# A change to a kernel

A Trainium2 kernel in raw Bass. Each change is traced through the code before it is run; then its result is given, and at the end why.

## The inputs

From the reference program:

~~~python
kernel_name = 'mk_adj_preln_d1_adj_r2_de90ef'
_drawn_inputs = setup_inputs
def setup_inputs(seed: int=0):
    np.random.seed(seed)
    _w = jnp.asarray
    def _rec_inputs():
        import jax
        import jax.numpy as jnp
        _gk = jax.random.key(seed)
        x = -0.0005207 + 1.001 * jax.random.normal(jax.random.fold_in(_gk, 1), (4096, 256), jnp.float32)
        _w = (1.0 + jnp.arange(4096, dtype=jnp.float32)) ** (-0.5)
        _w = _w / _w.mean()
        _pij = jnp.clip(0.000488281 * _w[:, None] * _w[None, :], 0.0, 1.0)
        _a = jax.random.uniform(jax.random.fold_in(_gk, 2), (4096, 4096)) < _pij
        _a = jnp.logical_or(_a, jnp.eye(4096, dtype=bool))
        _af = _a.astype(jnp.float32)
        _af = _af * jax.random.uniform(jax.random.fold_in(_gk, 3), (4096, 4096), jnp.float32, 0.05, 1)
        adj = _af
        return (x, adj)
    x, adj = _rec_inputs()
    def _L0_gnn_setup():
        import jax, jax.numpy as jnp
        import numpy as np
        N, D_IN, D_ATTN, STEPS, P_NUC, TAU = (2048, 256, 64, 2, 0.9, 1.0)
        LN_EPS = 1e-05
        def _xavier(key, shape):
            fan_in, fan_out = (shape[-2], shape[-1])
            lim = np.sqrt(6.0 / (fan_in + fan_out))
            return jax.random.uniform(key, shape, jnp.float32, -lim, lim)
        def _adj_from_feats(Xa, W1, W2, W3):
            Q = Xa @ W1
            K = Xa @ W3
            logits = Q @ W2 @ K.T / TAU
            idx = jnp.argsort(-logits, axis=1)
            vals = jnp.take_along_axis(logits, idx, axis=1)
            csum = jnp.cumsum(jax.nn.softmax(vals, axis=1), axis=1)
            k_i = jnp.sum(csum < P_NUC, axis=1) + 1
            ranks = jnp.arange(logits.shape[1])[None, :]
            keep_sorted = ranks < k_i[:, None]
            inv = jnp.argsort(idx, axis=1)
            keep = jnp.take_along_axis(keep_sorted, inv, axis=1)
            masked = jnp.where(keep, logits, -jnp.inf)
            return jax.nn.softmax(masked, axis=1)
        key = jax.random.key(seed)
        ks = jax.random.split(key, 9)
        return {'X': jax.random.normal(ks[0], (N, D_IN), jnp.float32), 'S': jax.random.uniform(ks[1], (N, N), jnp.float32), 'W1': _xavier(ks[2], (D_IN, D_ATTN)), 'W2': _xavier(ks[3], (D_ATTN, D_ATTN)), 'W3': _xavier(ks[4], (D_IN, D_ATTN)), 'U1': _xavier(ks[5], (STEPS, D_IN, D_IN)), 'U2': _xavier(ks[6], (STEPS, D_IN, D_IN)), 'U3': _xavier(ks[7], (STEPS, D_IN, D_IN)), 'gamma': jnp.ones((D_IN,), jnp.float32), 'beta': jnp.zeros((D_IN,), jnp.float32)}
    _L0_gnn_all = _L0_gnn_setup()
    _L0_gnn_in = {k: v for k, v in _L0_gnn_all.items() if k in ('W1', 'W2', 'W3', 'U1', 'U2', 'U3', 'gamma', 'beta')}
    del _L0_gnn_all
    return {'x': x, 'adj': adj, 'L0_gnn_W1': _L0_gnn_in['W1'], 'L0_gnn_W2': _L0_gnn_in['W2'], 'L0_gnn_W3': _L0_gnn_in['W3'], 'L0_gnn_U1': _L0_gnn_in['U1'], 'L0_gnn_U2': _L0_gnn_in['U2'], 'L0_gnn_U3': _L0_gnn_in['U3'], 'L0_gnn_gamma': _L0_gnn_in['gamma'], 'L0_gnn_beta': _L0_gnn_in['beta']}
def setup_inputs(seed=0):
    import zlib
    import numpy as np
    out = dict(_drawn_inputs(seed))
    spreads = {'L0_gnn_gamma': (1.0, 0.2), 'L0_gnn_beta': (0.0, 0.1)}
    factors = {}
    for name, (base, spread) in spreads.items():
        noise = np.random.default_rng([zlib.crc32(name.encode()), seed]).standard_normal(out[name].shape)
        drawn = base * np.exp(spread * noise) if base else spread * noise
        out[name] = jnp.asarray(drawn.astype(out[name].dtype))
    for name, factor in factors.items():
        out[name] = (out[name] * factor).astype(out[name].dtype)
    return out
~~~

## The kernel

This version passes the check below. Parts that the changes do not touch are left out, as marked.

~~~python
import math
import numpy as np
import concourse.bass as bass
from concourse import mybir
from contextlib import ExitStack
F32 = mybir.dt.float32
F32R = mybir.dt.float32r
BF16 = mybir.dt.bfloat16
U16 = mybir.dt.uint16
U32 = mybir.dt.uint32
ALU = mybir.AluOpType
ACT = mybir.ActivationFunctionType
AX_X = mybir.AxisListType.X
P = 128
N = 4096
D = 256
DC = D // P
DA = 64
T = N // P
LW = 1024
LCH = N // LW
BANK = 512
TB = 4
NTB = T // TB
UB = 6 * DC // TB
ROOM = 0.05
PIECE = 4
NPIECE = T // PIECE
RING = 4
GROUP = 4
NGROUP = T // GROUP
P_NUC = 0.9
EPS = 1e-5
PARTS = 4
BUFS = 3
BODY = (T - 5) // BUFS
POINTS = (2, 3)
AIMS = ((12.0, 14.0), (16.0, 16.0, 16.0, 18.0))
ROUNDS_OF_8 = (4, 6)
NSEG = 16
SEG = N // NSEG
PAD = 8
NEAR = 0.6
QUANTILE = 2.5632
DENSITY = 0.1755
FLOOR = 2.5e-4
AIM = 3.0
FADE = 0.7
EDGE = 0.02
ROUND_PASSES = 4
ROUNDS = 44
TOP = 1.0001
FAR = 1e5
SLACK = 4e-6
class Chain:
    def __init__(self, eng, sem):
        self.eng, self.sem, self.base, self.k = eng, sem, 0, 0
    def __call__(self, ins):
        self.mark(ins)
        self.wait()
    def mark(self, ins):
        ins.then_inc(self.sem, 1)
        self.k += 1
    def wait(self):
        self.eng.wait_ge(self.sem, self.base + self.k)
def build(nc, x, adj_t, W1, W2, W3, U1, U2, U3, gamma, beta, out):
    ctx = ExitStack()
    with ctx:
        def sb(name, shape, dt=F32):
            return ctx.enter_context(nc.sbuf_tensor(name, shape, dt))
        def ps(name, shape):
            return ctx.enter_context(nc.psum_tensor(name, shape, F32))
        def sem(name):
            return ctx.enter_context(nc.semaphore(name))
        h_dram = nc.dram_tensor("h_dram", [P, T, D], F32).ap()
        xa_dram = nc.dram_tensor("xa_dram", [T, P, D], F32).ap()
        q_dram = nc.dram_tensor("q_dram", [2, T, P, 2, P], F32).ap()
        nodes = sb("nodes", [P, T, D + 1])
        big = sb("big", [P, T, 2 * D])
        k_stack = sb("k_stack", [P, N], F32R)
        q_tile = sb("q_tile", [P, BUFS, 2, P], F32R)
        probs = sb("probs", [P, BUFS, N])
        dump = sb("dump", [P, N], mybir.dt.int8)
        adj_ring = sb("adj_ring", [P, RING, PIECE, P])
        scratch = sb("scratch", [P, NSEG * (SEG + PAD)])
        window = scratch[:, :].rearrange("p (k n) -> p k n", k=NSEG)
        tied = scratch[:, 0:N // 2].bitcast(BF16)
        rank = scratch[:, N // 2:N].bitcast(U16)
        xt = sb("xt", [P, 2, BANK])
        stage = sb("stage", [P, 6 * D])
        shared = sb("shared", [P, 4 * P])
        w3d = shared[:, 0:2 * P].rearrange("p (c n) -> p c n", c=DC)
        w1 = shared[:, 2 * P:3 * P].rearrange("p (c n) -> p c n", c=DC)
        w2d = shared[0:DA, 3 * P:4 * P]
        t1 = stage[0:DA, 4 * D:6 * D]
        q_parts = probs[:, 0:2, :]
        groups = [scratch[:, k * GROUP * D:(k + 1) * GROUP * D] for k in range(2)]
        u_all = sb("u_all", [P, 6, DC, D])
        ident = sb("ident", [P, P])
        gam = sb("gam", [P, D])
        bet = sb("bet", [P, D])
        xa_out = sb("xa_out", [P, 2, D])
        h_in = y_t = xa_out[:, 0, :]
        x_in = xa_out[:, 1, :]
        bn = sb("bn", [P, 6])
        ln_a = sb("ln_a", [P, T])
        rinv = sb("rinv", [P, T])
        cinv = sb("cinv", [P, T])
        ln_b, ln_c = rinv, cinv
        x_stats = stage[:, 0:6 * T].rearrange("p (t k) -> p t k", k=6)
        x_mean = stage[:, 6 * T:7 * T]
        small = sb("small", [P, 39])
        dbg = sb("dbg", [P, 10])
        part_min = sb("part_min", [P, BUFS, LCH])
        negmax = small[:, 4:7]
        rkept = small[:, 10:13]
        target = small[:, 13:14]
        thr = small[:, 14:15]
        negthr = small[:, 15:16]
        above = small[:, 16:17]
        limit = small[:, 17:18]
        kept = small[:, 18:19]
        numer = small[:, 19:20]
        ratio = small[:, 20:21]
        gap = small[:, 21:23]
        below = small[:, 23:24]
        upper = small[:, 24:25]
        way, least, most, slack = (small[:, k:k + 1] for k in (25, 32, 33, 34))
        cut, spare, floor, tie_count = (small[:, k:k + 1] for k in (35, 36, 37, 38))
        fin = small[:, 26:32]
        lo = sb("lo", [P, 2])
        hi = sb("hi", [P, 2])
        new = sb("new", [P, 3])
        reaches = sb("reaches", [P, 2], U32)
        misses = sb("misses", [P, 2], U32)
        sums = sb("sums", [P, BUFS, 2])
        points = sb("points", [P, BUFS, 3])
        minus = sb("minus", [P, 3])
        relus = sb("relus", [P, BUFS, 3])
        signs = sb("signs", [P, BUFS, 3])
        guess = sb("guess", [P, 16])
        fixed = sb("fixed", [P, 7])
        ends = sb("ends", [P, 4, 4])
        at_points = sb("at_points", [P, 3, 3])
        cand = shared[:, 0:8 * NSEG]
        cand_left = shared[:, P:P + 8 * NSEG]
        best = shared[:, 2 * P:2 * P + 8 * max(ROUNDS_OF_8)]
        best_sum = shared[:, 2 * P + 48:2 * P + 48 + 8 * max(ROUNDS_OF_8)]
        best_ok = cand_left
        cand_tied = shared[:, 3 * P:3 * P + 4 * NSEG].bitcast(BF16)
        cand_rank = shared[:, 3 * P + 64:3 * P + 64 + 4 * NSEG].bitcast(BF16)
        flag = sb("flag", [P, 32])
        flag_t = sb("flag_t", [P, 32])
        pad = sb("pad", [P, 2])
        flag_q = sb("flag_q", [P, 4])
        flag_i = sb("flag_i", [P, 1], mybir.dt.int32)
        logits = ps("logits", [P, 2, LW])
        tr = ps("tr", [P, 2, BANK])
        acc = ps("acc", [P, 2, D])
        sx = ps("sx", [P, BANK])
        x_loaded = [sem(f"x_loaded{k}") for k in range(PARTS)]
        w_loaded = sem("w_loaded")
        consts = sem("consts")
        var_ready = sem("var_ready")
        std_ready = sem("std_ready")
        affine_ready = sem("affine_ready")
        h_ready = sem("h_ready")
        h_stored = sem("h_stored")
        staged = sem("staged")
        p_tr_full = sem("p_tr_full")
        p_xt_ready = sem("p_xt_ready")
        t1_full = sem("t1_full")
        k_full = sem("k_full")
        t1_ready = sem("t1_ready")
        q_full = sem("q_full")
        kq_hi = sem("kq_hi")
        kq_done = sem("kq_done")
        q_stored = sem("q_stored")
        q_loaded = [sem(f"q_loaded{b}") for b in range(BUFS)]
        logits_full = sem("logits_full")
        logits_free = sem("logits_free")
        negmax_ready = sem("negmax_ready")
        exp_done = sem("exp_done")
# ... lines 184 to 212 left out
        def loads(u, s):
            return len(range(u % BUFS, T, BUFS)) * s
        def searched(t, s):
            return t + T * s
        def batches(t, s):
            return t * (NTB + UB) + T * NTB if s else t * NTB
        def batch_free(k):
            return k - 1 if k >= 2 else 0
        def at(t):
            return bass.ds(t, 1)
        @block.sync
        def _(sp):
# ... lines 225 to 227 left out
            def load_projections():
                sp.dma_start(w1[:, :, :], W1.rearrange("(c p) n -> p c n", p=P)).then_inc(w_loaded, 16)
                for half in range(2):
                    cols = slice(half * DA, (half + 1) * DA)
                    sp.dma_start(w3d[:, :, cols], W3.rearrange("(c p) n -> p c n", p=P)).then_inc(w_loaded, 16)
                    sp.dma_start(w2d[:, cols], W2).then_inc(w_loaded, 16)
            load_projections()
            for s in range(2):
                for j, U in enumerate((U1, U2, U3)):
                    sp.dma_start(u_all[:, 3 * s + j, :, :],
                                 U[s, :, :].rearrange("(c p) n -> p c n", p=P)).then_inc(w_loaded, 16)
# ... lines 239 to 249 left out
                def load_q(u, b):
                    sp.dma_start(q_tile[:, b, :, :].bitcast(F32), q_dram[s, at(u), :, :, :]).then_inc(q_loaded[b], 16)
                def load_adj(t, pieces):
                    for k in pieces:
                        n = t * NPIECE + (T * s * NPIECE + k)
                        if not isinstance(t, int) or n >= RING:
                            sp.wait_ge(adj_used, n + (1 - RING))
                            if s == 0:
                                sp.wait_ge(cols_added, n + (1 - RING))
                        sp.dma_start(adj_ring[:, k % RING, :, :],
                                     adj_t[at(t), :, k * PIECE:(k + 1) * PIECE, :]).then_inc(adj_loaded[k % RING], 16)
                def finish_rows(t):
                    if not isinstance(t, int) or t > 0:
                        sp.wait_ge(o_ready, t)
                        sp.dma_start(out[bass.ds(t * P - P, P), :], x_in).then_inc(o_stored, 16)
                        sp.wait_ge(o_stored, t * 16)
                    sp.dma_start(h_in.rearrange("p (a d) -> p a d", a=1), h_dram[:, at(t), :]).then_inc(hx_loaded, 16)
                    sp.dma_start(x_in, x[bass.ds(t * P, P), :]).then_inc(hx_loaded, 16)
                def tile(t, b, last=False):
                    if not last:
                        sp.wait_ge(logits_full, t * LCH + (T * s * LCH + LCH))
                        load_q(t + 3, b)
                    load_adj(t, range(RING))
                    if s == 1 and not (isinstance(t, int) and t == 0):
                        finish_rows(t - 1)
                    load_adj(t, range(RING, NPIECE))
# ... lines 276 to 310 left out
                def copy_group(g, b):
                    if s == 0:
                        pool.wait_ge(h_ready, g * GROUP + GROUP)
                    if not isinstance(g, int) or g >= 2:
                        pool.wait_ge(p_tr_full, g * 2 + (2 * NGROUP * s - 2))
                    pool.tensor_copy(groups[b].rearrange("p (j d) -> p j d", d=D),
                                     nodes[:, bass.ds(g * GROUP, GROUP), 0:D]).then_inc(staged, 1)
# ... lines 318 to 322 left out
                def add_columns(t, pieces):
                    for k in pieces:
                        pool.wait_ge(adj_loaded[k % RING], t * (16 * NPIECE // RING) + 16 * (k // RING + 1))
                        cols = big[:, k * PIECE:(k + 1) * PIECE, D:D + P]
                        pool.tensor_tensor(out=cols, in0=cols, in1=adj_ring[:, k % RING, :, :],
                                           op=ALU.add).then_inc(cols_added, 1)
                        pool.wait_ge(cols_added, t * NPIECE + (k + 1))
                if s == 0:
                    def tile(t):
                        add_columns(t, range(NPIECE))
                else:
                    pool.wait_ge(big_ready, T)
                    def tile(t):
                        if not isinstance(t, int) or t > 0:
                            pool.wait_ge(xt_used, batches(t, s))
                        pool.tensor_copy(stage[:, 0:2 * D].rearrange("p (a d) -> p a d", a=1), big[:, at(t), :]).then_inc(copied, 1)
                        pool.tensor_copy(stage[:, 2 * D:3 * D].rearrange("p (a d) -> p a d", a=1), nodes[:, at(t), 0:D]).then_inc(copied, 1)
# ... lines 340 to 343 left out
        def _(act):
# ... lines 345 to 351 left out
            for s in range(2):
                def transposed(g):
                    for c in range(DC):
                        act.wait_ge(p_tr_full, g * 2 + (2 * NGROUP * s + c + 1))
                        act.activation(xt[:, c, :], tr[:, c, :], ACT.Copy).then_inc(p_xt_ready, 1)
                def project(g, last=False):
                    act.wait_ge(t1_full, g + (NGROUP * s + 1))
                    act.activation(t1, logits[0:DA, 0, BANK:2 * BANK], ACT.Copy).then_inc(t1_ready, 1)
                    act.wait_ge(k_full, g + (NGROUP * s + 1))
                    act.activation(k_stack[:, bass.ds(g * BANK, BANK)], logits[:, 0, 0:BANK], ACT.Copy).then_inc(kq_hi, 1)
                    if not last:
                        transposed(g + 1)
                    act.wait_ge(q_full, g + (NGROUP * s + 1))
                    act.activation(q_parts[:, 0, bass.ds(g * BANK, BANK)].bitcast(F32R), logits[:, 1, 0:BANK],
                                   ACT.Copy).then_inc(kq_hi, 1)
# ... lines 367 to 370 left out
                def search_pass(t, b, k):
# ... lines 372 to 384 left out
                    elif k == 1:
# ... lines 386 to 396 left out
                        q.mark(act.activation(point0, spread, ACT.Identity, scale=2.0, bias=lead))
                        q(act.activation(points[:, b, 0:1], spread, ACT.Exp, scale=2.0, bias=lead))
                        q.mark(act.activation(minus[:, 0:1], points[:, b, 0:1], ACT.Copy, scale=-1.0))
                        q.mark(act.activation(next1, root, ACT.Identity, scale=-2 * P_NUC / DENSITY, bias=point0))
                        q(act.activation(next2, root, ACT.Identity, scale=-4 * P_NUC / DENSITY, bias=point0))
                    elif k % 2 == 0:
                        act.wait_ge(passes_done, done)
                        act.activation(dump[:, :], probs[:, b, :], ACT.Relu, bias=minus[:, e:e + 1],
                                       accum_out=relus[:, b, e:e + 1]).then_inc(passes_done, 1)
                    else:
                        act.wait_ge(passes_done, done)
                        act.activation(dump[:, :], probs[:, b, :], ACT.Sign, bias=minus[:, e:e + 1],
                                       accum_out=signs[:, b, e:e + 1]).then_inc(passes_done, 1)
                        if e < 2:
                            log_next = (next1, next2)[e]
                            act.wait_ge(passes_done, done + 1)
                            q(act.activation(left, signs[:, b, e:e + 1], ACT.Identity, scale=0.5, bias=fixed[:, 2 + e + 3 * s:3 + e + 3 * s]))
                            q(act.activation(gain, left, ACT.Identity, scale=points[:, b, e:e + 1], bias=relus[:, b, e:e + 1]))
                            if e == 0:
                                q.mark(act.activation(next2, gain, ACT.Identity, scale=rate, bias=next2))
                            q(act.activation(left, gain, ACT.Identity, scale=rate, bias=log_next))
                            q(act.activation(left, left, ACT.Relu, scale=-1.0, bias=fixed[:, 4:5]))
                            q(act.activation(points[:, b, e + 1:e + 2], left, ACT.Exp, scale=-1.0, bias=fixed[:, 4:5]))
                            q.mark(act.activation(minus[:, e + 1:e + 2], points[:, b, e + 1:e + 2], ACT.Copy, scale=-1.0))
                        if e == POINTS[s] - 1:
                            if e < 2:
# ... lines 423 to 428 left out
                def to_sbuf(t, k):
                    act.wait_ge(tr_full, batches(t, s) + (k + 1))
                    act.wait_ge(xt_used, batches(t, s) + batch_free(k))
                    act.activation(xt[:, k % 2, :], tr[:, k % 2, :], ACT.Copy).then_inc(xt_ready, 1)
                def inverse_std(t):
                    act.wait_ge(var2_ready, t + 1)
                    act.activation(fin[:, 1:2], fin[:, 0:1], ACT.Ln).then_inc(log_done, 1)
                    act.wait_ge(log_done, t + 1)
                    act.activation(fin[:, 2:3], fin[:, 1:2], ACT.Exp, scale=-0.5).then_inc(rstd_ready, 1)
# ... lines 438 to 481 left out
                def transpose_group(g, b):
                    pe.wait_ge(staged, g + (NGROUP * s + 1))
                    if not isinstance(g, int) or g > 0:
                        pe.wait_ge(p_xt_ready, g * 2 + NGROUP * s * 2)
                    for c in range(DC):
                        for j in range(GROUP):
                            ins = nc.tensor.transpose(tr[:, c, j * P:(j + 1) * P],
                                                      groups[b][:, j * D + c * P:j * D + (c + 1) * P], ident[:, :])
                        ins.then_inc(p_tr_full, 1)
# ... lines 491 to 514 left out
                def logit_rows(t, b, nth, parts=range(LCH)):
                    pe.wait_ge(q_loaded[b], nth * 16 + loads(b, s) * 16)
                    for k in parts:
                        n = t * LCH + (T * s * LCH + k)
                        if not isinstance(t, int) or n >= 2:
                            pe.wait_ge(logits_free, n - 1)
                        for j in range(LW // BANK):
                            cols = slice(k * LW + j * BANK, k * LW + (j + 1) * BANK)
                            o = logits[:, k % 2, j * BANK:(j + 1) * BANK]
                            nc.tensor.matmul(o, q_tile[:, b, 0, :], k_stack[:, cols], start=True, stop=False)
                            ins = nc.tensor.matmul(o, q_tile[:, b, 1, :], k_stack[:, cols], start=False, stop=True)
                        ins.then_inc(logits_full, 1)
                def adj_piece(t, k):
                    if k == 0:
                        pe.wait_ge(sx_read, t + T * s)
                    width = D + 1 if s == 0 else 2 * D
                    src = nodes if s == 0 else big
                    pe.wait_ge(adj_loaded[k % RING],
                               t * (16 * NPIECE // RING) + (T * s * NPIECE // RING + k // RING + 1) * 16)
                    for c in range(PIECE):
                        ch = k * PIECE + c
                        ins = nc.tensor.matmul(sx[:, 0:width], adj_ring[:, k % RING, c, :], src[:, ch, 0:width],
                                               start=ch == 0, stop=ch == T - 1)
                    ins.then_inc(adj_used, 1)
                def batch(t, k, block_of):
                    pe.wait_ge(xt_ready, batches(t, s) + batch_free(k))
                    for j in range(TB):
                        ins = nc.tensor.transpose(tr[:, k % 2, j * P:(j + 1) * P], block_of(k, j), ident[:, :])
                    ins.then_inc(tr_full, 1)
                def attend(t, b, logits_of=None):
                    def block_of(k, j):
                        return probs[:, b, (k * TB + j) * P:(k * TB + j + 1) * P]
                    pe.wait_ge(masked, t + (T * s + 1))
                    batch(t, 0, block_of)
                    if not isinstance(t, int) or t + s > 0:
                        pe.wait_ge(xa_ready, t + T * s)
                    if s and not (isinstance(t, int) and t == 0):
                        pe.wait_ge(y_read, t)
                    for k in range(NTB):
                        if k + 1 < NTB:
                            batch(t, k + 1, block_of)
                        adj_piece(t, k)
                        pe.wait_ge(xt_ready, batches(t, s) + (k + 1))
                        for j in range(TB):
                            ch = k * TB + j
                            ins = nc.tensor.matmul(acc[:, 0, :], xt[:, k % 2, j * P:(j + 1) * P], nodes[:, ch, 0:D],
                                                   start=ch == 0, stop=ch == T - 1)
                        ins.then_inc(xt_used, 1)
                        if logits_of is not None and k in (NTB // 2, NTB - 2):
                            half = (k - NTB // 2) // (NTB // 2 - 2) * 2
                            logit_rows(t + 3, b, logits_of, range(half, half + 2))
                def u_products(t):
                    def block_of(k, j):
                        n = (k - NTB) * TB + j
                        return stage[:, n * P:(n + 1) * P]
                    pe.wait_ge(copied, t * 2 + 2)
                    pe.wait_ge(sx_read, t + (T + 1))
                    pe.wait_ge(xa_ready, t + (T + 1))
                    batch(t, NTB, block_of)
                    for k in range(NTB, NTB + UB):
                        if k + 1 < NTB + UB:
                            batch(t, k + 1, block_of)
                        pe.wait_ge(xt_ready, batches(t, s) + (k + 1))
                        for j in range(TB):
                            n = (k - NTB) * TB + j
                            ins = nc.tensor.matmul(acc[:, 1, :], xt[:, k % 2, j * P:(j + 1) * P],
                                                   u_all[:, n // DC, n % DC, :], start=n == 0, stop=n == UB * TB - 1)
                        ins.then_inc(xt_used, 1)
                def tile(t, b, nth):
                    left = T - t if isinstance(t, int) else T
                    attend(t, b, nth + 1 if left > 3 else None)
                    if s:
                        u_products(t)
                logit_rows(0, 0, 1)
                logit_rows(1, 1, 1)
                logit_rows(2, 2, 1)
                tile(0, 0, 1)
                tile(1, 1, 1)
                with pe.Fori(0, BODY) as i:
                    for k in range(2, BUFS + 2):
                        tile(i * BUFS + k, k % BUFS, i + (k // BUFS + 1))
                for t in range(T - 3, T):
                    tile(t, t % BUFS, t // BUFS + 1)
        @block.vector
        def _(dve):
            v = nc.vector
            seq = Chain(dve, dve_seq)
            def carry_wait():
                v.tensor_copy(pad[:, 1:2], pad[:, 0:1])
            def variance(mean, var, half, stat):
                v.tensor_tensor(mean, stat(1), stat(4), ALU.add)
                v.tensor_tensor(half, stat(1), stat(4), ALU.subtract)
                seq(v.tensor_tensor(var, stat(2), stat(5), ALU.add))
                v.tensor_scalar(mean, mean, 0.5, None, ALU.mult)
                v.tensor_scalar(var, var, 1.0 / D, EPS, ALU.mult, ALU.add)
                seq(v.scalar_tensor_tensor(out=half, in0=half, scalar=0.25, in1=half, op0=ALU.mult, op1=ALU.mult))
                return v.tensor_tensor(var, var, half, ALU.add)
            v.memset(flag[:, :], 0.0)
            v.memset(dbg[:, :], 0.0)
            v.memset(ends[:, 1, :], TOP)
            v.memset(fixed[:, 0:1], FLOOR)
            v.memset(fixed[:, 4:5], TOP / 2 - 0.5)
            v.memset(fixed[:, 1:2], math.log(2 / (DENSITY * N)))
            v.memset(fixed[:, 2:3], AIMS[0][0] + N / 2)
            v.memset(fixed[:, 3:4], AIMS[0][1] + N / 2)
            v.memset(fixed[:, 5:6], AIMS[1][0] + N / 2)
            v.memset(fixed[:, 6:7], AIMS[1][1] + N / 2)
            seq(v.memset(pad[:, :], 0.0))
            for k in range(PARTS):
                dve.wait_ge(x_loaded[k], 16)
                with dve.Fori(k * T // PARTS, (k + 1) * T // PARTS) as t:
                    v.bn_stats(x_stats[:, at(t), :].rearrange("p a d -> p (a d)"),
                               nodes[:, at(t), 0:D].rearrange("p a d -> p (a d)")).then_inc(dve_seq, 1)
            seq.base, seq.k = T + 1, 0
            dve.wait_ge(dve_seq, T + 1)
            variance(x_mean, ln_a[:, :], ln_b[:, :], lambda k: x_stats[:, :, k]).then_inc(var_ready, 1)
            dve.wait_ge(std_ready, 1)
            seq(v.reciprocal(ln_c[:, :], ln_b[:, :]))
            seq(v.tensor_tensor(ln_b[:, :], ln_c[:, :], ln_c[:, :], ALU.mult))
            seq(v.tensor_tensor(ln_b[:, :], ln_b[:, :], ln_a[:, :], ALU.mult))
            seq(v.tensor_scalar(ln_b[:, :], ln_b[:, :], -0.5, 1.5, ALU.mult, ALU.add))
            seq(v.tensor_tensor(ln_a[:, :], ln_c[:, :], ln_b[:, :], ALU.mult))
            seq(v.tensor_tensor(ln_b[:, :], x_mean, ln_a[:, :], ALU.mult))
            v.tensor_scalar(ln_b[:, :], ln_b[:, :], -1.0, None, ALU.mult).then_inc(affine_ready, 1)
            def renew():
                seq.wait()
                dve.sem_clear(dve_seq)
                seq.base, seq.k = 0, 0
            renew()
            for s in range(2):
                with dve.Fori(0, NGROUP) as g:
                    kcols = bass.ds(g * BANK, BANK)
                    dve.wait_ge(kq_hi, g * 2 + (NGROUP * s * 2 + 1))
                    v.tensor_tensor(k_stack[DA:P, kcols], logits[DA:P, 0, 0:BANK], k_stack[DA:P, kcols].bitcast(F32),
                                    ALU.subtract).then_inc(kq_done, 1)
                    dve.wait_ge(kq_hi, g * 2 + (NGROUP * s * 2 + 2))
                    v.tensor_tensor(q_parts[:, 1, kcols].bitcast(F32R), logits[:, 1, 0:BANK], q_parts[:, 0, kcols],
                                    ALU.subtract).then_inc(kq_done, 1)
                def evacuate(t, b, parts=range(LCH)):
                    for k in parts:
                        dve.wait_ge(logits_full, t * LCH + (T * s * LCH + k + 1))
                        v.tensor_scalar(probs[:, b, k * LW:(k + 1) * LW], logits[:, k % 2, :], -1.0, None, ALU.mult,
                                        ALU.min, accum_out=part_min[:, b, k:k + 1]).then_inc(logits_free, 1)
                    if LCH - 1 in parts:
                        dve.wait_ge(logits_free, t * LCH + (T * s + 1) * LCH)
                        v.tensor_reduce(negmax[:, b:b + 1], part_min[:, b, :], AX_X, ALU.min).then_inc(negmax_ready, 1)
                def finish(t):
                    dve.wait_ge(xt_used, batches(t + 1, 1))
                    dve.wait_ge(hx_loaded, (t + 1) * 32)
                    v.tensor_tensor(y_t, acc[:, 1, :], h_in, ALU.add).then_inc(y_read, 1)
                    dve.wait_ge(y_read, t + 1)
                    seq(v.bn_stats(bn[:, :], y_t))
                    variance(fin[:, 4:5], fin[:, 0:1], fin[:, 3:4], lambda k: bn[:, k:k + 1]).then_inc(var2_ready, 1)
                def finish_rest(t):
                    dve.wait_ge(rstd_ready, t + 1)
                    v.tensor_tensor(x_in, x_in, bet[:, :], ALU.add)
                    seq(v.tensor_scalar(fin[:, 3:4], fin[:, 2:3], fin[:, 2:3], fin[:, 0:1], ALU.mult, ALU.mult))
                    seq(v.tensor_scalar(fin[:, 3:4], fin[:, 3:4], -0.5, 1.5, ALU.mult, ALU.add))
                    seq(v.tensor_scalar(fin[:, 3:4], fin[:, 3:4], fin[:, 2:3], None, ALU.mult))
                    seq(v.tensor_scalar(y_t, y_t, fin[:, 4:5], fin[:, 3:4], ALU.subtract, ALU.mult))
                    seq(v.tensor_tensor(y_t, y_t, gam[:, :], ALU.mult))
                    v.tensor_tensor(x_in, y_t, x_in, ALU.add).then_inc(o_ready, 1)
                def signed_sums(b, q):
                    n = POINTS[s]
                    t, excess, over = points[:, b, 0:n], at_points[:, 0, 0:n], at_points[:, 1, 0:n]
                    z = sums[:, b, 0:1]
                    v.tensor_scalar(target, z, P_NUC, None, ALU.mult)
                    v.tensor_scalar(slack, z, 1 - P_NUC * (1 + SLACK), None, ALU.mult)
                    v.tensor_scalar(ends[:, 2, n:n + 1], z, 1 - P_NUC, None, ALU.mult)
                    v.tensor_scalar(ends[:, 3, n:n + 1], z, -P_NUC, None, ALU.mult)
                    q(v.tensor_scalar(excess, signs[:, b, 0:n], 0.5, N / 2, ALU.mult, ALU.add))
                    q(v.tensor_tensor(excess, excess, t, ALU.mult))
                    q(v.tensor_tensor(excess, relus[:, b, 0:n], excess, ALU.add))
                    q(v.tensor_scalar(excess, excess, target, None, ALU.subtract))
                    q(v.tensor_scalar(over, excess, 0.0, None, ALU.is_ge))
                def upper_end(b, q):
                    n = POINTS[s]
                    t, excess, over = points[:, b, 0:n], at_points[:, 0, 0:n], at_points[:, 1, 0:n]
                    v.scalar_tensor_tensor(out=ends[:, 1, 0:n], in0=over, scalar=2.0, in1=t, op0=ALU.mult, op1=ALU.add)
                    q(v.scalar_tensor_tensor(out=ends[:, 3, 0:n], in0=over, scalar=-FAR, in1=excess, op0=ALU.mult, op1=ALU.add))
                    v.tensor_reduce(hi[:, 0:1], ends[:, 1, 0:n + 1], AX_X, ALU.min)
                    q(v.tensor_reduce(hi[:, 1:2], ends[:, 3, 0:n + 1], AX_X, ALU.max))
                def lower_end(b, q):
                    n = POINTS[s]
                    t, excess, over, under = points[:, b, 0:n], at_points[:, 0, 0:n], at_points[:, 1, 0:n], at_points[:, 2, 0:n]
                    v.tensor_scalar(ends[:, 0, n:n + 1], sums[:, b, 0:1], 0.99 * (1 - P_NUC) / N, None, ALU.mult)
                    v.tensor_tensor(ends[:, 0, 0:n], over, t, ALU.mult)
                    q(v.tensor_scalar(under, excess, 0.0, None, ALU.is_lt))
                    q(v.scalar_tensor_tensor(out=ends[:, 2, 0:n], in0=under, scalar=FAR, in1=excess, op0=ALU.mult, op1=ALU.add))
                    v.tensor_reduce(lo[:, 0:1], ends[:, 0, 0:n + 1], AX_X, ALU.max)
                    q(v.tensor_reduce(lo[:, 1:2], ends[:, 2, 0:n + 1], AX_X, ALU.min))
                def between(q, aim):
                    v.scalar_tensor_tensor(out=numer, in0=lo[:, 0:1], scalar=-aim, in1=lo[:, 1:2], op0=ALU.mult, op1=ALU.subtract)
                    q(v.tensor_tensor(gap, hi[:, 0:2], lo[:, 0:2], ALU.subtract))
                    v.reciprocal(ratio, gap[:, 1:2])
                    v.tensor_scalar(least, lo[:, 0:1], 1.0005, None, ALU.mult)
                    v.tensor_scalar(most, hi[:, 0:1], 0.9995, None, ALU.mult)
                    q(v.tensor_tensor(way, numer, gap[:, 0:1], ALU.mult))
                    q(v.tensor_scalar(way, way, ratio, lo[:, 0:1], ALU.mult, ALU.add))
                    q(v.tensor_scalar(new[:, 0:1], way, least, most, ALU.max, ALU.min))
                def place_cut(point, q):
                    v.tensor_scalar(new[:, 0:1], hi[:, 0:1], 0.9995, point, ALU.mult, ALU.min)
                    q(v.scalar_tensor_tensor(out=spare, in0=hi[:, 0:1], scalar=NEAR * 8 * ROUNDS_OF_8[s], in1=hi[:, 1:2],
                                             op0=ALU.mult, op1=ALU.add))
                    q(v.tensor_scalar(spare, spare, 0.0, hi[:, 0:1], ALU.is_ge, ALU.mult))
                    q(v.tensor_tensor(cut, spare, new[:, 0:1], ALU.max))
                def to_ends(q):
                    v.tensor_scalar(reaches[:, :], new[:, 1:2].to_broadcast([P, 2]), 0.0, None, ALU.is_ge)
                    q(v.tensor_scalar(misses[:, :], new[:, 1:2].to_broadcast([P, 2]), 0.0, None, ALU.is_lt))
                    carry_wait()
                    v.copy_predicated(lo[:, :], reaches[:, :], new[:, 0:2])
                    q(v.copy_predicated(hi[:, :], misses[:, :], new[:, 0:2]))
                def find_cut(b, q):
                    signed_sums(b, q)
                    upper_end(b, q)
                    if s == 0:
                        place_cut(points[:, b, 2:3], q)
                        return
                    lower_end(b, q)
                    between(q, AIMS[1][2])
                    whole = probs[:, b, :].rearrange("p (k n) -> p k n", k=NSEG)
                    q(v.scalar_tensor_tensor(out=window[:, :, 0:SEG], in0=whole, scalar=new[:, 0:1],
                                             in1=whole, op0=ALU.is_ge, op1=ALU.mult, accum_out=new[:, 2:3]))
                    q(v.tensor_tensor(new[:, 1:2], new[:, 2:3], target, ALU.subtract))
                    to_ends(q)
                    between(q, AIMS[1][3])
                    place_cut(new[:, 0:1], q)
                def next_point(q, edge=EDGE):
                    v.scalar_tensor_tensor(out=numer, in0=lo[:, 0:1], scalar=-AIM, in1=lo[:, 1:2], op0=ALU.mult, op1=ALU.subtract)
                    q(v.tensor_tensor(gap, hi[:, 0:2], lo[:, 0:2], ALU.subtract))
                    v.reciprocal(ratio, gap[:, 1:2])
                    v.tensor_tensor(way, numer, gap[:, 0:1], ALU.mult)
                    v.scalar_tensor_tensor(out=least, in0=gap[:, 0:1], scalar=edge, in1=lo[:, 0:1], op0=ALU.mult, op1=ALU.add)
                    q(v.scalar_tensor_tensor(out=most, in0=gap[:, 0:1], scalar=1 - edge, in1=lo[:, 0:1], op0=ALU.mult, op1=ALU.add))
                    q.mark(v.tensor_scalar(way, way, ratio, lo[:, 0:1], ALU.mult, ALU.add))
                    v.tensor_scalar(lo[:, 1:2], lo[:, 1:2], FADE, None, ALU.mult)
                    v.tensor_scalar(hi[:, 1:2], hi[:, 1:2], FADE, None, ALU.mult)
                    q.wait()
                    q(v.tensor_scalar(new[:, 0:1], way, least, most, ALU.max, ALU.min))
                def weigh(b, q, edge=EDGE):
                    q(v.scalar_tensor_tensor(out=scratch[:, 0:N], in0=probs[:, b, :], scalar=new[:, 0:1],
                                             in1=probs[:, b, :], op0=ALU.is_ge, op1=ALU.mult, accum_out=new[:, 2:3]))
                    mass = new[:, 2:3].to_broadcast([P, 2])
                    v.tensor_scalar(reaches[:, :], mass, target, None, ALU.is_ge)
                    v.tensor_scalar(misses[:, :], mass, target, None, ALU.is_lt)
                    q(v.tensor_tensor(new[:, 1:2], new[:, 2:3], target, ALU.subtract))
                    carry_wait()
                    v.copy_predicated(lo[:, :], reaches[:, :], new[:, 0:2])
                    q(v.copy_predicated(hi[:, :], misses[:, :], new[:, 0:2]))
                    next_point(q, edge)
                def isolate(b, q):
                    rounds = ROUNDS_OF_8[s]
                    whole = probs[:, b, :].rearrange("p (k n) -> p k n", k=NSEG)
                    q(v.scalar_tensor_tensor(out=window[:, :, 0:SEG], in0=whole, scalar=cut, in1=whole,
                                             op0=ALU.is_lt, op1=ALU.mult, accum_out=below))
                    v.tensor_scalar(ratio, below, slack, -FAR, ALU.is_le, ALU.mult)
                    v.tensor_tensor(upper, sums[:, b, 0:1], below, ALU.subtract)
                    for k in range(NSEG - 1):
                        v.max(cand[:, 8 * k:8 * k + 8], window[:, k, 0:SEG])
                    q(v.max(cand[:, 8 * NSEG - 8:], window[:, NSEG - 1, 0:SEG]))
                    v.tensor_tensor(upper, upper, ratio, ALU.add)
                    v.reduce_max(floor, cand[:, 7::8], AX_X)
                    left = cand
                    for r in range(rounds):
# ... lines 779 to 782 left out
                    found, csum, ok = (x[:, 0:8 * rounds] for x in (best, best_sum, best_ok))
                    q(v.tensor_tensor_scan(csum, found, found, upper, ALU.add, ALU.max))
                    q(v.scalar_tensor_tensor(out=ok, in0=csum, scalar=target, in1=found, op0=ALU.is_ge, op1=ALU.mult))
                    q(v.reduce_max(thr, ok, AX_X))
                    v.tensor_scalar(negthr, thr, -1.0, None, ALU.mult)
                    if s == 0:
                        v.tensor_scalar(ratio, thr, floor, 2.0, ALU.is_le, ALU.mult)
                        q(v.tensor_scalar(cand_left[:, :], cand[:, :], thr, None, ALU.is_equal, ALU.add, accum_out=tie_count))
                        q(v.tensor_scalar(flag[:, 0:1], tie_count, 1.5, ratio, ALU.is_ge, ALU.add))
                        return
                    v.tensor_scalar(flag[:, 0:1], thr, floor, None, ALU.is_le)
                    v.tensor_scalar(cand_tied[:, :], cand[:, :], thr, None, ALU.is_equal)
                    q(v.tensor_scalar(ok, found, thr, None, ALU.is_equal))
                    q(v.scalar_tensor_tensor(out=ok, in0=csum, scalar=target, in1=ok, op0=ALU.is_lt, op1=ALU.mult,
                                             accum_out=tie_count))
                    v.tensor_scalar(limit, tie_count, 1.5, None, ALU.add)
                    v.scalar_tensor_tensor(out=cand_left[:, :], in0=cand[:, :], scalar=thr, in1=cand[:, :], op0=ALU.is_ge, op1=ALU.mult)
                    q(v.tensor_tensor_scan(cand_rank[:, :], cand_tied[:, :], cand_tied[:, :], 0.0, ALU.add, ALU.max))
                    q(v.scalar_tensor_tensor(out=cand_tied[:, :], in0=cand_rank[:, :], scalar=limit, in1=cand_tied[:, :],
                                             op0=ALU.is_gt, op1=ALU.mult))
                    q(v.scalar_tensor_tensor(out=cand_left[:, :], in0=cand_tied[:, :], scalar=negthr, in1=cand_left[:, :],
                                             op0=ALU.mult, op1=ALU.add))
                    for k in range(NSEG):
                        q.mark(v.match_replace(window[:, k, 0:SEG + PAD], cand_left[:, 8 * k:8 * k + 8], window[:, k, 0:SEG + PAD], 0.0))
                    q.wait()
                def settle(b, q):
                    q(v.scalar_tensor_tensor(out=scratch[:, 0:N], in0=probs[:, b, :], scalar=hi[:, 0:1],
                                             in1=probs[:, b, :], op0=ALU.is_lt, op1=ALU.mult, accum_out=below))
                    q.mark(v.tensor_tensor(upper, sums[:, b, 0:1], below, ALU.subtract))
                    q(v.max(best[:, 0:8], scratch[:, 0:N]))
                    q(v.tensor_tensor_scan(best_sum[:, 0:8], best[:, 0:8], best[:, 0:8], upper, ALU.add, ALU.max))
                    v.tensor_copy(best_ok[:, 8:9], best[:, 7:8])
                    q(v.scalar_tensor_tensor(out=best_ok[:, 0:8], in0=best_sum[:, 0:8], scalar=target, in1=best[:, 0:8],
                                             op0=ALU.is_ge, op1=ALU.mult))
                    q(v.reduce_max(thr, best_ok[:, 0:9], AX_X))
                    v.tensor_scalar(negthr, thr, -1.0, None, ALU.mult)
                    q(v.scalar_tensor_tensor(out=best_sum[:, 0:8], in0=best[:, 0:8], scalar=thr, in1=best[:, 0:8],
                                             op0=ALU.is_gt, op1=ALU.mult, accum_out=above))
                    q(v.tensor_tensor(above, above, upper, ALU.add))
                def any_flag(q):
                    q(v.transpose(flag_t[:, :], flag[:, :]))
                    q(v.reduce_max(flag_q[:, 0:1], flag_t[:, :], AX_X))
                    v.tensor_copy(flag_q[0:32, 1:2], flag_q[32:64, 0:1])
                    v.tensor_copy(flag_q[0:32, 2:3], flag_q[64:96, 0:1])
                    q(v.tensor_copy(flag_q[0:32, 3:4], flag_q[96:128, 0:1]))
                    q(v.reduce_max(flag_i[0:32, :], flag_q[0:32, :], AX_X))
                    carry_wait()
                    return dve.value_load(flag_i[0:1, 0:1], min_val=0, max_val=9)
                def ties(b, q):
                    v.reciprocal(ratio, thr)
                    q(v.tensor_scalar(tied, probs[:, b, :], thr, None, ALU.is_equal))
                    q(v.tensor_scalar(numer, target, above, ratio, ALU.subtract, ALU.mult))
                    q(v.tensor_tensor_scan(rank, tied, tied, 0.0, ALU.add, ALU.max))
                    v.tensor_scalar(limit, numer, 1.0, 1.5, ALU.add, ALU.max)
                    q(v.scalar_tensor_tensor(out=flag[:, 0:1], in0=numer, scalar=-ROOM, in1=rank[:, N - 1:N],
                                             op0=ALU.add, op1=ALU.is_gt))
                def drop_ties(b, q):
                    q(v.scalar_tensor_tensor(out=tied, in0=rank, scalar=limit, in1=tied, op0=ALU.is_ge, op1=ALU.mult))
                    q(v.scalar_tensor_tensor(out=probs[:, b, :], in0=tied, scalar=negthr, in1=probs[:, b, :],
                                             op0=ALU.mult, op1=ALU.add))
                def again(b):
                    rnd = Chain(dve, round_seq)
                    next_point(rnd)
                    for n in range(ROUND_PASSES):
                        weigh(b, rnd, edge=0.5 if n == ROUND_PASSES - 2 else EDGE)
                    settle(b, rnd)
                    ties(b, rnd)
                    any_flag(rnd)
                    dve.sem_clear(round_seq)
                def resolve(b, q):
                    q(v.tensor_tensor(dbg[:, s:s + 1], dbg[:, s:s + 1], flag[:, 0:1], ALU.add))
                    for ii, xx in enumerate((cut, below, slack, thr, floor, target, upper)):
                        q(v.scalar_tensor_tensor(out=dbg[:, 2 + ii:3 + ii], in0=flag[:, 0:1], scalar=xx, in1=dbg[:, 2 + ii:3 + ii], op0=ALU.mult, op1=ALU.max))
                    if s == 0:
                        lower_end(b, q)
                    v.tensor_copy(new[:, 0:1], cut)
                    q(v.tensor_tensor(upper, sums[:, b, 0:1], below, ALU.subtract))
                    q(v.tensor_tensor(new[:, 1:2], upper, target, ALU.subtract))
                    to_ends(q)
                    v.memset(new[:, 0:1], TOP)
                    q(v.tensor_scalar(new[:, 1:2], target, -1.0, None, ALU.mult))
                    q(v.copy_predicated(hi[:, :], reaches[:, :], new[:, 0:2]))
                    again(b)
                    with dve.If(dve.value_load(flag_i[0:1, 0:1], min_val=0, max_val=9) > 0):
                        with dve.Fori(0, ROUNDS):
                            with dve.If(dve.value_load(flag_i[0:1, 0:1], min_val=0, max_val=9) > 0):
                                again(b)
                    drop_ties(b, q)
                    if s:
                        whole = probs[:, b, :].rearrange("p (k n) -> p k n", k=NSEG)
                        v.memset(window[:, :, SEG:], 0.0)
                        q(v.scalar_tensor_tensor(out=window[:, :, 0:SEG], in0=whole, scalar=thr, in1=whole,
                                                 op0=ALU.is_lt, op1=ALU.mult))
                def read_adj_product(t, first):
                    dve.wait_ge(adj_used, (t + 1) * NPIECE + T * s * NPIECE)
                    if s == 0:
                        seq.mark(v.tensor_tensor(big[:, at(t), 0:D].rearrange("p a d -> p (a d)"), sx[:, 0:D],
                                            nodes[:, at(t), 0:D].rearrange("p a d -> p (a d)"), ALU.add))
                        v.tensor_scalar(rinv[:, at(t)], sx[:, D:D + 1], 1.0, 1e-12, ALU.add, ALU.max)\
                            .then_inc(sx_read, 1)
                        return
                    if not first:
                        dve.wait_ge(xt_used, batches(t, s))
                    seq(v.tensor_tensor(stage[:, 3 * D:5 * D], sx[:, :],
                                        big[:, at(t), :].rearrange("p a d -> p (a d)"), ALU.add))
                    seq(v.tensor_scalar(stage[:, 3 * D:4 * D], stage[:, 3 * D:4 * D], rinv[:, at(t)], None, ALU.mult))
                    v.tensor_scalar(stage[:, 4 * D:5 * D], stage[:, 4 * D:5 * D], cinv[:, at(t)], None, ALU.mult)\
                        .then_inc(sx_read, 1)
                def mask(t, b):
                    isolate(b, seq)
                    with dve.If(any_flag(seq) > 0):
                        tie = Chain(dve, tie_seq)
                        resolve(b, tie)
                        dve.sem_clear(tie_seq)
                    if s == 0:
                        seq(v.scalar_tensor_tensor(out=probs[:, b, :], in0=probs[:, b, :], scalar=thr, in1=probs[:, b, :],
                                                   op0=ALU.is_ge, op1=ALU.mult, accum_out=kept))
                    else:
                        whole = probs[:, b, :].rearrange("p (k n) -> p k n", k=NSEG)
                        seq(v.scalar_tensor_tensor(out=whole, in0=whole, scalar=1.0, in1=window[:, :, 0:SEG],
                                                   op0=ALU.mult, op1=ALU.subtract, accum_out=kept))
                    v.reciprocal(rkept[:, b:b + 1], kept).then_inc(masked, 1)
                def choose(t, b):
                    dve.wait_ge(search_done, searched(t + 1, s))
                    find_cut(b, seq)
                    mask(t, b)
                def tile(t, b):
                    early = t if isinstance(t, int) else T
                    left = T - t if isinstance(t, int) else T
                    if s and early >= 1:
                        finish(t - 1)
                    if left > 1:
                        choose(t + 1, (b + 1) % BUFS)
                    if s and early >= 1:
                        finish_rest(t - 1)
                    if left > 3:
                        dve.wait_ge(tr_full, batches(t, s) + NTB)
                        evacuate(t + 3, b)
                    read_adj_product(t, early == 0)
                    renew()
                if s:
                    v.memset(window[:, :, SEG:], 0.0)
# ... lines 925 to 947 left out
def kernel(x, adj, L0_gnn_W1, L0_gnn_W2, L0_gnn_W3, L0_gnn_U1, L0_gnn_U2, L0_gnn_U3, L0_gnn_gamma, L0_gnn_beta):
    import concourse.bacc as bacc
    from concourse.bass_utils import run_bass_kernel_spmd
    def arr(a):
        return np.ascontiguousarray(np.asarray(a))
# ... lines 953 to 961 left out
    args = [nc.dram_tensor(n, a.shape, mybir.dt.from_np(a.dtype), kind="ExternalInput").ap()
            for n, a in arrays.items()]
    out = nc.dram_tensor("out_dram", (N, D), F32, kind="ExternalOutput").ap()
# ... lines 965 to 968 left out
~~~

## The check

Each version is built for the chip and then run in the instruction-level simulator with its race detector on. The run must end, and the outputs must be finite and agree with the reference within bounds. A version can fail by a data race, a semaphore race, a deadlock, NaN or inf, wrong values, a read of memory that it has not written, or a refusal by the build. The simulator fills memory that was never written with NaN and refuses most reads of bytes that still belong to an earlier tile. The race detector takes semaphore waits and drains, with what follows from them, as order. Queue order serves between TensorE's matmuls and transposes, except in the row-tile case below; on another engine it does not order a compute instruction's write after an earlier compute instruction's read, whatever the distance. It also counts as data races, when nothing orders them, two engines on one PSUM bank and 32-partition quadrant, reads included; two matmuls from different row tiles of one tiling mode into one bank and quadrant; and two Pool instructions in which different Q7 cores both read or both write the same 16 partitions, the cores being counted from each operand's start partition. A wait on an engine's compute instruction covers its earlier compute instructions. Most reads of SBUF or PSUM bytes last written under another tensor's name are refused, padding included.

## Change 1, to the kernel above

~~~diff
--- before.py
+++ after.py
@@ -110,7 +110,7 @@
         x_stats = stage[:, 0:6 * T].rearrange("p (t k) -> p t k", k=6)
         x_mean = stage[:, 6 * T:7 * T]
         small = sb("small", [P, 39])
-        dbg = sb("dbg", [P, 10])
+        dbg = sb("dbg", [P, 30])
         part_min = sb("part_min", [P, BUFS, LCH])
         negmax = small[:, 4:7]
         rkept = small[:, 10:13]
@@ -611,6 +611,10 @@
                 return v.tensor_tensor(var, var, half, ALU.add)
             v.memset(flag[:, :], 0.0)
             v.memset(dbg[:, :], 0.0)
+            v.memset(lo[:, :], 0.0)
+            v.memset(new[:, :], 0.0)
+            v.memset(points[:, :, :], 0.0)
+            v.memset(relus[:, :, :], 0.0)
             v.memset(ends[:, 1, :], TOP)
             v.memset(fixed[:, 0:1], FLOOR)
             v.memset(fixed[:, 4:5], TOP / 2 - 0.5)
@@ -851,7 +855,7 @@
                     dve.sem_clear(round_seq)
                 def resolve(b, q):
                     q(v.tensor_tensor(dbg[:, s:s + 1], dbg[:, s:s + 1], flag[:, 0:1], ALU.add))
-                    for ii, xx in enumerate((cut, below, slack, thr, floor, target, upper)):
+                    for ii, xx in enumerate([cut, below, slack, thr, floor, target, hi[:, 0:1], lo[:, 0:1]]+[points[:, b, kk:kk+1] for kk in range(3)]+[relus[:, b, kk:kk+1] for kk in range(3)]+[new[:, 0:1], new[:, 2:3], lo[:, 1:2]]):
                         q(v.scalar_tensor_tensor(out=dbg[:, 2 + ii:3 + ii], in0=flag[:, 0:1], scalar=xx, in1=dbg[:, 2 + ii:3 + ii], op0=ALU.mult, op1=ALU.max))
                     if s == 0:
                         lower_end(b, q)
~~~

### Trace

1. Hunks in order.
 - `dbg` widens from `[P, 10]` to `[P, 30]`, 80 more bytes per partition.
 - Four DVE memsets are added in the preamble, on `lo`, `new`, `points` and `relus`, before `seq(v.memset(pad[:, :], 0.0))`.
 - The loop in `resolve` goes from 7 scalars to a longer list. `upper` is dropped; `hi`, `lo`, `points`, `relus` and `new` columns join. Each entry is one chained `scalar_tensor_tensor` on `tie_seq`.

2. Space. The big buffers: nodes 32896, big 65536, k_stack 16384, q_tile 3072, probs 49152, dump 4096, adj_ring 8192, scratch 16896, xt 4096, stage 6144, shared 2048, u_all 12288. These give 220800. ident, gam, bet and xa_out add 4608, making 225408. The small ones after change: bn 24, three [P,T] tensors 384, small 156, dbg 120, part_min 48, lo/hi/new/reaches/misses 44, sums/points/minus/relus/signs 144, guess/fixed/ends/at_points 192, the flags and pad 284. Total 226804. The Trainium skill's SBUF page gives 224 KiB active, 229376, so the sum is 2572 bytes under that line. Rounding each small tensor to 32 bytes costs under 400. The same page's 208 KiB usable figure would already exclude the earlier 226724, yet that version builds, so the descriptor scratch is not taken in full here. Growth of 80 bytes fits under the 224 KiB line.

3. Index range in `dbg`. The list has 6 + 2 + 3 + 3 + 3 = 17 entries, so `ii` = 0..16 and the columns are 2..18. The last slice is `dbg[:, 18:19]`, below 30. `v.memset(dbg[:, :], 0.0)` covers all 30, so `in1` is always written.

4. Operand legality. Each `xx` is `[P, 1]`, for example `points[:, b, kk:kk+1]`, the same form as `points[:, b, 2:3]` already passed to `place_cut`. `flag[:, 0:1]`, `xx` and `dbg` are all fp32 in SBUF starting at partition 0, so no quadrant mismatch arises. The four memsets are plain fp32.

5. Is any new scalar unwritten at s = 0? `lo` gets its first real write in `lower_end`, called after the loop; `v.memset(lo[:, :], 0.0)` closes both columns. `new[:, 2:3]` is written only by `weigh` or the s = 1 branch of `find_cut`; `v.memset(new[:, :], 0.0)` closes it. `relus[:, b, 2:3]` has no pass at s = 0 because POINTS[0] = 2; its memset closes it. `points[:, b, 2:3]` comes from ACT at e = 1. `hi[:, 0:1]` comes from `upper_end`. At s = 1 all have real writers or earlier contents.

6. Do the preamble memsets race with ACT, which writes `points` and `relus`? Program order on DVE places them before `seq(v.memset(pad...))`, whose wait covers them. ACT's search works on exponentials of rows whose `negmax_ready` comes from DVE's `evacuate`, far later. The head of `search_pass` is left out; its printed passes on `probs[:, b, :]` need data that DVE evacuated after the memsets. Ordered. On DVE, later writes to `lo` and `new` also follow the pad wait.

7. Do the reads in `resolve` race with ACT? `choose(t, ...)` waits `search_done` at `searched(t + 1, s)`, then `signed_sums` already reads `points` and `relus` of that buffer. The e = 1 write of `points[:, b, 2:3]` is needed by `place_cut` at s = 0 behind the same wait. First trip: tile(0) chooses row 1 in buffer 1. The next user of buffer 1 is row 4, evacuated in tile(1), after row 1's mask. A middle trip t = 10 chooses row 11 in buffer 2, and row 14 is evacuated in tile(11). The last choice is row 31 in buffer 1 with no successor. At the s boundary the next search again follows DVE's evacuation. Every new read is chained by `q(...)`, so it is complete before `masked` and before the later `negmax_ready`. No race.

8. Write-after-read on DVE. `v.tensor_copy(new[:, 0:1], cut)` follows the loop; the last `q` waited for all reads. `lower_end` writes `lo` after that too. Dropping `upper` leaves `q(v.tensor_tensor(upper, ...))` with its inputs unchanged and finished.

9. Semaphore counts. `tie` is built anew inside each If, with base 0; ten more increments raise `k` by ten and each wait follows at once. `dve.sem_clear(tie_seq)` comes after the final chained wait. At s = 0 the last `q` in `drop_ties` waits on the total; at s = 1 the window write does. `dve_seq` gains no mark from the bare memsets, so `T + 1` still holds: pad 1 plus 32 `bn_stats`.

10. Values. `flag` is finite, and the new scalars are finite: zeros, probabilities, sums, or an excess raised by FAR. `dbg` feeds no printed computation, so outputs stay as before. Whether a left-out line in `kernel` or the tail copies `dbg` is not visible.

11. The riskiest new access is the `resolve` read of `relus[:, b, 2:3]` and `lo` at s = 0, closed by `v.memset(relus[:, :, :], 0.0)` and `v.memset(lo[:, :], 0.0)`. The cross-engine side is closed by the `search_done` wait. No fault was found, so the forecast is a pass, with small doubt over space and left-out uses of `dbg`.

Verdict before the run: it passes the check (chance of passing: 93 in 100).

### Result

The version passed the check.

## Why change 1 passed

A near version read memory that it had not written, or went out of bounds:

~~~text
RuntimeError: Attempt to read data for sbuf tensor lo (id: 29) accessed memory that's uninitialized
~~~

From that version to this one:

~~~diff
--- before.py
+++ after.py
@@ -612,4 +612,8 @@
             v.memset(flag[:, :], 0.0)
             v.memset(dbg[:, :], 0.0)
+            v.memset(lo[:, :], 0.0)
+            v.memset(new[:, :], 0.0)
+            v.memset(points[:, :, :], 0.0)
+            v.memset(relus[:, :, :], 0.0)
             v.memset(ends[:, 1, :], TOP)
             v.memset(fixed[:, 0:1], FLOOR)
~~~

The riskiest place is the first `resolve` at s = 0. `find_cut` returns after `upper_end` and `place_cut`, so nothing has written `lo`. `lower_end(b, q)`, its first computed writer, stands after the `dbg` loop, whose eighth scalar is now `lo[:, 0:1]`. `v.memset(lo[:, :], 0.0)` in the preamble supplies those bytes.

The near version differs only by lacking the four memsets, and its message names `lo` as uninitialized. That confirms a taken `resolve` branch. By the code, the stop is in the first `resolve` at s = 0, because at s = 1 `find_cut` runs `lower_end` first.

By the same reasoning `relus[:, b, 2:3]` (no third point, `POINTS[0]` is 2) and `new[:, 2:3]` (first written by `weigh`) also need their memsets at s = 0. The message does not reach them, so this is not run. `points[:, b, 0:3]` has printed ACT writers before `search_done`, so its memset looks unnecessary.

The deciding rule is the stated check: memory never written is refused when a VectorE compute instruction reads it, as the `dbg` loop does here. Each loop entry is chained by `q(...)`, so the next writes of `new` and `lo` follow the reads. The results go only to `dbg`, which no printed computation of the output uses.

On a chip. No chip run of this version is shown, and a pass in the simulator leaves that open.

The trace in hindsight. The forecast was right. Step 5 decided it: it asked who writes each new scalar before the s = 0 loop and closed `lo`, `new[:, 2:3]` and `relus[:, b, 2:3]` with their memsets. The space sum recounts to 226804 bytes, 2572 under the 224 KiB line, the list to 17 entries ending at column 18, and the growth to ten increments. Step 2's remark on descriptor scratch is an inference from the earlier build; the pass settles that the 80 bytes fit. Step 6 leaned partly on the left-out head of `search_pass`, and step 10 on an unseen tail; the pass settles both for the simulator.

To carry over. When a debug dump inside a conditional branch starts reading more state, find for each column and each loop phase the write that precedes it; here one phase computed `lo` only after the dump.
